# A change to a kernel

A Trainium2 kernel in raw Bass. Each change is traced through the code before it is run; then its result is given, and at the end why.

## The inputs

From the reference program:

~~~python
kernel_name = 'mk_seq_preln_d2_jaxref_r8_55b5d8'
~~~

The reference program's inputs, by name, type and shape:

~~~text
L0_attn_x: float32 [1, 2048, 128]
L0_attn_wqkv: float32 [3072, 128]
L0_attn_wo: float32 [128, 1024]
L0_attn_q_norm_w: float32 [64]
L0_attn_k_norm_w: float32 [64]
L0_ffn_wqkv: float32 [2, 128, 1536]
L0_ffn_q_scale: float32 [2, 64]
L0_ffn_k_scale: float32 [2, 64]
L0_ffn_wo: float32 [2, 512, 128]
L0_ffn_ln_g: float32 [2, 128]
L0_ffn_ln_b: float32 [2, 128]
L0_ffn_w1: float32 [2, 128, 682]
L0_ffn_b1: float32 [2, 682]
L0_ffn_w2: float32 [2, 341, 128]
L0_ffn_b2: float32 [2, 128]
L1_attn_Wq: float32 [128, 1024]
L1_attn_bq: float32 [1024]
L1_attn_Wk: float32 [128, 64]
L1_attn_bk: float32 [64]
L1_attn_Wv: float32 [128, 64]
L1_attn_bv: float32 [64]
L1_attn_Wo: float32 [1024, 128]
L1_attn_bo: float32 [128]
L1_ffn_router_w: float32 [128, 8]
L1_ffn_router_b: float32 [8]
L1_ffn_w1: float32 [8, 128, 512]
L1_ffn_b1: float32 [8, 512]
L1_ffn_w2: float32 [8, 512, 128]
L1_ffn_b2: float32 [8, 128]
~~~

## The kernel

This version passes the check below. Parts that the changes do not touch are left out, as marked.

~~~python
from contextlib import ExitStack
import concourse.bass as bass
from concourse import mybir
import numpy as np
F32 = mybir.dt.float32
F16 = mybir.dt.float16
BF16 = mybir.dt.bfloat16
U32 = mybir.dt.uint32
ACT = mybir.ActivationFunctionType
ALU = mybir.AluOpType
AX_X = mybir.AxisListType.X
P = 128
T = 2048
NT = T // P
C = 128
HEADS = 16
HD = 64
QG = 4
# ... lines 19 to 22 left out
M_UNIT = 64.0
# ... lines 24 to 30 left out
        self.nc, self.stage, self.held = nc, stage, []
# ... lines 32 to 45 left out
def layernorm_stage(nc, ps, x, xn, xnT, ident, stage, loads=(), low=None):
    CH = 4
    with ExitStack() as ctx:
        sem = Sems(nc, ctx, stage)
# ... lines 50 to 55 left out
        rstd_done, const_done, xn_done = sem("rstd_done"), sem("const_done"), sem("xn_done")
# ... lines 57 to 109 left out
def causal_attention_stage(nc, stage, ps, x, xn_h, xn_l, const, WT_h, WT_l, WoD, cosw, sinw, loads=()):
# ... lines 111 to 128 left out
    with ExitStack() as ctx:
        sem = Sems(nc, ctx, stage)
# ... lines 131 to 134 left out
        V = [sb(f"V{n}", [P, NT, HD], F32) for n in range(3)]
# ... lines 136 to 144 left out
        cleared = sem("cleared")
# ... lines 146 to 156 left out
        CLEARED = 7
# ... lines 158 to 501 left out
        def _(pool):
# ... lines 503 to 535 left out
            def fillings():
# ... lines 537 to 548 left out
def opening_stage(nc, ps, stage, const, x, x_in, loads, wqkv, wo2, tabs, normw, xn_h, xn_l, WT_h, WT_l, WoD, cosw, sinw):
# ... lines 550 to 553 left out
    with ExitStack() as ctx:
        sem = Sems(nc, ctx, stage)
# ... lines 556 to 566 left out
        stats_done, mv_done, veps_done, rstd_done, xn_done = (sem(n) for n in ("stats_done", "mv_done", "veps_done", "rstd_done", "xn_done"))
# ... lines 568 to 571 left out
        def destination(n):
# ... lines 573 to 576 left out
            if what == "qkv":
                heads = slice(8 * (f % 2), 8 * (f % 2) + 8)
# ... lines 579 to 620 left out
        def _(dve):
# ... lines 622 to 637 left out
            def tables(a):
                half, scale, w = HD // 2, HD ** -0.5 if a == 0 else 1.0, normw[:, a, :].unsqueeze(1)
                dve.wait_ge(tabs_loaded, TABS_IN)
                for dst, tab, cols, wcols in ((cosw, 0, slice(0, HD), slice(0, HD)),
                                              (sinw, 1, slice(0, half), slice(half, HD)),
                                              (sinw, 1, slice(half, HD), slice(0, half))):
                    nc.vector.scalar_tensor_tensor(
                        out=dst[:, a, :, cols], in0=tabs[:, tab, :, cols], scalar=scale,
                        in1=w[:, :, wcols].to_broadcast([P, NT, wcols.stop - wcols.start]),
                        op0=ALU.mult, op1=ALU.mult).then_inc(tabled, 1)
# ... lines 648 to 663 left out
        def _(pool):
            pool.memset(const["ones"][:], 1.0).then_inc(filled, 1)
# ... lines 666 to 669 left out
            for g in range(GROUPS):
                cols = slice(QG * g, QG * g + QG)
                pool.wait_ge(mv_done, QG * g + QG)
                pool.tensor_tensor(veps[:, cols], mv[:, cols, 1], const["eps"][:].to_broadcast([P, QG]), ALU.add).then_inc(veps_done, 1)
                pool.wait_ge(veps_done, g + 1)
                pool.tensor_tensor(rstd[:, cols], veps[:, cols], const["minus_half"][:].to_broadcast([P, QG]), ALU.pow).then_inc(rstd_done, 1)
# ... lines 676 to 687 left out
LAYERS = 2
LH = 8
WIN = 64
INNER = LH * HD
HID = C * 4 * 2 // 3
HCH = [(c, min(P, HID - c)) for c in range(0, HID, P)]
def local_stage(nc, stage, ps, x, xf, const, ins, rows, loads=()):
    LAG_S, LAG_O = 2, 4
    RQ, RV, RP = 3, 5, 3
    B_Q, B_K, B_V, B_QT, B_KT, B_S, B_X = 0, 1, 2, 3, 4, 5, 7
    with ExitStack() as ctx:
        sem = Sems(nc, ctx, stage)
        def sb(name, shape, dt):
            return ctx.enter_context(nc.sbuf_tensor(f"{stage}_{name}", shape, dt))
        wqkv = sb("wqkv", [P, 3 * INNER], F32)
        wo = sb("wo", [P, INNER // P, C], F32)
# ... lines 704 to 718 left out
        V = [sb(f"v{n}", [P, INNER], F32) for n in range(RV)]
# ... lines 720 to 738 left out
        stats0, mv0 = sb("stats0", [P, NT, 6], F32), sb("mv0", [P, NT, 2], F32)
        veps0, rstd0 = sb("veps0", [P, NT], F32), sb("rstd0", [P, NT], F32)
        stats0_done, mv0_done, veps0_done = sem("stats0_done"), sem("mv0_done"), sem("veps0_done")
        rstd0_done, xn_done = sem("rstd0_done"), sem("xn_done")
        cleared = sem("cleared")
# ... lines 744 to 750 stand in the diff
        qk_ready, v_ready = sem("qk_ready"), sem("v_ready")
        raw_ready, sq_ready, v_out = sem("raw_ready"), sem("sq_ready"), sem("v_out")
        v_shifted = [sem(f"v_shifted{n}") for n in range(RV)]
# ... lines 754 to 777 left out
        def group_after(tau, lag):
            g, rest = divmod(tau - lag - LAG_O - QG + 1, QG)
            return g if rest == 0 and 0 <= g < GROUPS - 1 else None
# ... lines 781 to 790 stand in the diff
                    sp.dma_start(dst, src).then_inc(loaded, 16)
            with sp.Fori(0, LAYERS) as i:
                sp.wait_ge(cleared, i + 1)
                sp.dma_start(w1[:], ins["L0_ffn_w1"][bass.ds(i, 1)].rearrange("a p n -> (a p) n")).then_inc(f_in, 16)
                for n, (c, m) in enumerate(HCH):
                    sp.dma_start(w2[0:m, n, :], ins["L0_ffn_w2"][bass.ds(i, 1), c:c + m, :].rearrange("a p n -> (a p) n")).then_inc(f_in, 16)
                    for a in range(2):
                        sp.dma_start(b1[0:m, a, n:n + 1], ins["L0_ffn_b1"][bass.ds(i, 1), a * HID + c:a * HID + c + m].rearrange("a p -> p a")).then_inc(f_in, 16)
                sp.dma_start(lng[:], ins["L0_ffn_ln_g"][bass.ds(i, 1)].rearrange("a p -> p a")).then_inc(f_in, 16)
                sp.dma_start(lnb[:], ins["L0_ffn_ln_b"][bass.ds(i, 1)].rearrange("a p -> p a")).then_inc(f_in, 16)
                sp.dma_start(b2[:], ins["L0_ffn_b2"][bass.ds(i, 1)].rearrange("a e -> (a e)").partition_broadcast(P)).then_inc(f_in, 16)
                def shift_input(g):
                    first, end = QG * g, QG * g + QG
                    sp.wait_ge(y_added, i * NT + end)
                    sp.dma_start(h[1:P, first:end, C // 2:C], xf[0:P - 1, first:end, C // 2:C]).then_inc(h_shifted[g], 16)
                    first = max(first, 1)
                    sp.dma_start(h[0:1, first:end, C // 2:C], xf[P - 1:P, first - 1:end - 1, C // 2:C]).then_inc(h_shifted[g], 16)
                for j in range(NT):
                    if group_after(j, 1) is not None:
                        shift_input(group_after(j, 1))
                    sp.wait_ge(v_out, i * NT + j + 1)
                    if j >= RV:
                        sp.wait_ge(o_ready, i * NT + j - RV + 1)
                    sp.dma_start(Vs[j % RV][0:WIN, :], V[max(j - 1, 0) % RV][WIN:P, :]).then_inc(v_shifted[j % RV], 16)
                    sp.dma_start(Vs[j % RV][WIN:P, :], V[j % RV][0:WIN, :]).then_inc(v_shifted[j % RV], 16)
                for g in range(GROUPS):
                    if QG * g + QG + LAG_O >= NT:
# ... lines 818 to 823 stand in the diff
            setup = []
            def then(op):
                setup.append(op)
# ... lines 827 to 829 left out
            pool.memset(h[0:1, 0, C // 2:C], 0.0).then_inc(cleared, 1)
            pool.wait_ge(cleared, 1)
            for g in range(GROUPS):
                cols = slice(QG * g, QG * g + QG)
                pool.wait_ge(mv0_done, QG * g + QG)
                pool.tensor_tensor(veps0[:, cols], mv0[:, cols, 1], const["eps"][:].to_broadcast([P, QG]), ALU.add).then_inc(veps0_done, 1)
                pool.wait_ge(veps0_done, g + 1)
                pool.tensor_tensor(rstd0[:, cols], veps0[:, cols], const["minus_half"][:].to_broadcast([P, QG]), ALU.pow).then_inc(rstd0_done, 1)
# ... lines 838 to 847 left out
            with pool.Fori(0, LAYERS) as i:
                def copy_input(g):
                    pool.wait_ge(y_added, i * NT + QG * g + QG)
                    rows_ = slice(QG * g, QG * g + QG)
                    pool.tensor_tensor(h[:, rows_, 0:C // 2], xf[:, rows_, 0:C // 2],
                                       const["ones"][:].unsqueeze(2).to_broadcast([P, QG, C // 2]), ALU.mult).then_inc(h_copied, 1)
                def deviation(g):
                    pool.wait_ge(mv_ready, i * NT + QG * g + QG)
                    cols = slice(QG * g, QG * g + QG)
                    pool.tensor_tensor(veps[:, cols], mv[:, cols, 1], const["eps"][:].to_broadcast([P, QG]), ALU.add).then_inc(veps_ready, 1)
# ... lines 858 to 860 left out
                for tau in steps():
# ... lines 862 to 866 left out
                    if 0 <= j < NT:
                        pool.wait_ge(rsum_ready, i * NT + j + 1)
                        pool.tensor_tensor(probs[j % RP][:], probs[j % RP][:], rsum[j % 2][:].unsqueeze(2).to_broadcast([P, LH, P]),
                                           ALU.mult).then_inc(p_scaled, 1)
                    j = tau
                    if 0 <= j < NT:
# ... lines 873 to 877 left out
                        pool.tensor_tensor(sq[j % 2][:, :, :, half:HD], raw[j % 2][:, :, :, 0:half],
                                           w[:, 1:4:2, :, half:HD].to_broadcast([P, 2, LH, half]), ALU.mult).then_inc(sinB_ready, 1)
# ... lines 880 to 892 left out
                pool.tensor_tensor(veps[:, 0:1], rstd[:, 0:1], const["ones"][:], ALU.mult).then_inc(cleared, 1)
        @block.tensor
        def _(pe):
            pe.wait_ge(cleared, 1)
            with pe.Fori(0, LAYERS) as i:
# ... lines 898 to 922 left out
                def feed_out(g):
# ... lines 924 to 927 left out
                    for m in range(QG):
                        for n, (c, w) in enumerate(HCH):
# ... lines 930 to 932 left out
                                                  start=(n == 0), stop=(n == NCH - 1))
                    mm.then_inc(f_ready, 1)
                for tau in steps():
# ... lines 936 to 942 stand in the diff
                        ht = hT[:, j * P:(j + 1) * P]
                        nc.tensor.matmul(ps[:, B_Q, :], ht, wqkv[:, 0:INNER], start=True, stop=True)
                        nc.tensor.matmul(ps[:, B_K, :], ht, wqkv[:, INNER:2 * INNER], start=True, stop=True).then_inc(qk_ready, 1)
# ... lines 946 to 971 left out
                    if 0 <= j < NT:
# ... lines 973 to 975 left out
                        nc.tensor.matmul(ps[:, B_V, :], ht, wqkv[:, 2 * INNER:3 * INNER], start=True, stop=True).then_inc(v_ready, 1)
# ... lines 977 to 1014 left out
                    if 0 <= j < NT:
                        if j == 0:
                            pe.wait_ge(cleared, i + 1)
# ... lines 1018 to 1021 left out
                        pe.wait_ge(xn_done, j + 1)
                        nc.tensor.transpose(ps[:, B_X, 0:P], xf[:, j, :], const["ident"][:]).then_inc(xT_turned, 1)
# ... lines 1024 to 1029 stand in the diff
                    if tau == NT + 1:
                        hidden(0, 0)
                for g in range(1, GROUPS + 1):
# ... lines 1033 to 1039 left out
        def _(act):
            act.wait_ge(cleared, 1)
            with act.Fori(0, LAYERS) as i:
# ... lines 1043 to 1051 left out
                for tau in steps():
                    j = tau
                    if 0 <= j < NT:
# ... lines 1055 to 1057 left out
                        nc.scalar.activation(raw[j % 2][:], ps[:, B_Q:B_K + 1, :].rearrange("p a (k e) -> p a k e", e=HD), ACT.Copy).then_inc(raw_ready, 1)
# ... lines 1059 to 1066 left out
                    if 0 <= j < NT:
                        act.wait_ge(pT_turned, i * NT + j + 1)
                        nc.scalar.activation(pT[j % 2][:, 0:4, :], ps[:, B_S, :].rearrange("p (k n) -> p k n", n=P), ACT.Copy).then_inc(pT_outA, 1)
# ... lines 1070 to 1081 left out
                    if 0 <= j < NT:
                        act.wait_ge(o_ready, i * NT + j + 1)
                        nc.scalar.activation(oT[j % 2][:], ps[:, B_X, :].rearrange("p (k n) -> p k n", n=P), ACT.Copy).then_inc(o_out, 1)
# ... lines 1085 to 1090 left out
                    if 0 <= j < NT:
# ... lines 1092 to 1095 left out
                        nc.scalar.activation(V[j % RV][:], ps[:, B_V, :], ACT.Copy).then_inc(v_out, 1)
                    j = tau + 1
                    if 0 <= j < NT:
                        act.wait_ge(xT_turned, i * NT + j + 1)
                        nc.scalar.activation(hT[0:C // 2, j * P:(j + 1) * P], ps[0:C // 2, B_X, 0:P], ACT.Copy)
                        nc.scalar.activation(hT[C // 2:C, j * P + 1:(j + 1) * P + 1], ps[C // 2:C, B_X, 0:P], ACT.Copy).then_inc(xT_out, 1)
# ... lines 1102 to 1113 left out
        def _(dve):
            half = HD // 2
            def table(n):
                a, part = divmod(n, 3)
                w = qks[:, a, :].unsqueeze(1)
                if part == 0:
                    op = nc.vector.tensor_tensor(wtab[:, 2 * a], tab[:, 2 * a], w.to_broadcast([P, NT, HD]), ALU.mult)
                else:
                    to, of = slice((part - 1) * half, part * half), slice((2 - part) * half, (3 - part) * half)
# ... lines 1123 to 1139 stand in the diff
            with dve.Fori(0, LAYERS) as i:
                dve.wait_ge(tabled, i * 6 + 6)
                def statistics(g):
                    dve.wait_ge(h_copied, i * GROUPS + g + 1)
                    dve.wait_ge(h_shifted[g], i * 32 + 32)
                    for t in range(QG * g, QG * g + QG):
                        nc.vector.bn_stats(stats[:, t, :], h[:, t, :]).then_inc(stats_ready, 1)
                def aggregates(g):
                    for t in range(QG * g, QG * g + QG):
                        nc.vector.bn_aggr(mv[:, t, :], stats[:, t, :]).then_inc(mv_ready, 1)
# ... lines 1150 to 1158 left out
                def product(g, n):
# ... lines 1160 to 1164 left out
                    nc.vector.scalar_tensor_tensor(out=hh[g % 2][n][0:w, :], in0=ps[0:w, hidden_bank(u, 0), :], scalar=b1[0:w, 0, n:n + 1],
                                                   in1=gl[u % 2][0:w, :], op0=ALU.add, op1=ALU.mult).then_inc(hh_ready, 1)
# ... lines 1167 to 1172 left out
                for tau in steps():
# ... lines 1174 to 1186 left out
                    if 0 <= j < NT:
# ... lines 1188 to 1191 left out
                        nc.vector.tensor_tensor(qk[j % RQ][:], raw[j % 2][:], w[:, 0:4:2].to_broadcast([P, 2, LH, HD]), ALU.mult).then_inc(cos_ready, 1)
# ... lines 1193 to 1212 left out
                    if 0 <= j < NT:
                        dve.wait_ge(rot_ready, i * NT + j + 1)
                        dve.wait_ge(rinv_ready, i * NT + j + 1)
                        nc.vector.tensor_tensor(qk[j % RQ][:].rearrange("p a k e -> p (a k) e"), qk[j % RQ][:].rearrange("p a k e -> p (a k) e"),
                                                rinv[j % 2][:].unsqueeze(2).to_broadcast([P, 2 * LH, HD]), ALU.mult).then_inc(qk_scaled, 1)
                    j = tau - LAG_O
                    if 0 <= j < NT:
                        dve.wait_ge(y_ready, i * NT + j + 1)
                        dve.wait_ge(xn_done, j + 1)
                        nc.vector.tensor_tensor(xf[:, j, :], ps[:, B_QT, 0:C], xf[:, j, :], ALU.add).then_inc(y_added, 1)
# ... lines 1223 to 1225 left out
                    if 0 <= j < NT:
# ... lines 1227 to 1230 left out
                        nc.vector.tensor_tensor(sq[j % 2][:, :, :, 0:half], raw[j % 2][:, :, :, half:HD],
                                                w[:, 1:4:2, :, 0:half].to_broadcast([P, 2, LH, half]), ALU.mult).then_inc(sinA_ready, 1)
                        nc.vector.tensor_scalar(ssc[j % 2][:], ss[j % 2][:], 1e-24, 0.0, ALU.max, ALU.add).then_inc(ssc_ready, 1)
                feed_add(0)
                for g in range(1, GROUPS):
# ... lines 1236 to 1239 left out
                    if g == 1:
                        statistics(GROUPS - 1)
                        dve.wait_ge(stats_ready, i * NT + NT)
                        dve.wait_ge(f_in, i * F_IN + F_IN)
# ... lines 1244 to 1254 stand in the diff
    QW = QG * P
    HEAD = (slice(0, HQ * P), slice(HQ * P, QW))
    RING = NT
# ... lines 1258 to 1262 left out
    with ExitStack() as ctx:
        sem = Sems(nc, ctx, stage)
        def sb(name, shape, dt):
            return ctx.enter_context(nc.sbuf_tensor(f"{stage}_{name}", shape, dt))
# ... lines 1267 to 1270 left out
        oT = [sb(f"oT{n}", [P, HQ * P], F32) for n in range(2)]
        ones = sb("ones", [P, HD], F32)
        negm = [sb(f"negm{n}", [P, QG], F32) for n in range(2)]
# ... lines 1274 to 1280 stand in the diff
        st_ready, probs_ready, pv_done = sem("st_ready"), sem("probs_ready"), sem("pv_done")
        added = {who: sem(f"added_{who}") for who in ("pool", "dve")}
        merged, o_out = sem("merged"), sem("o_out")
        den_ready, rden_ready, o_scaled, y_ready, y_added = sem("den_ready"), sem("rden_ready"), sem("o_scaled"), sem("y_ready"), sem("y_added")
        CLEARED = 6
# ... lines 1286 to 1288 left out
        @block.tensor
        def _(pe):
            def queries(u):
# ... lines 1292 to 1297 stand in the diff
                    nc.tensor.matmul(bank, w_h, xn_h[:, rows], start=True, stop=False)
                    nc.tensor.matmul(bank, w_h, xn_l[:, rows], start=False, stop=False)
                    mm = nc.tensor.matmul(bank, w_l, xn_h[:, rows], start=False, stop=True)
                mm.then_inc(q_made, 1)
            def for_maximum(u, m):
# ... lines 1303 to 1306 left out
                cols = slice(m * P, (m + 1) * P)
                for c in range(NT // CHUNK):
                    keys = slice(c * CHUNK * P, (c + 1) * CHUNK * P)
                    half, k = ((slice(0, HD), k_hl), (slice(HD, P), k_uh))[c % 2]
# ... lines 1311 to 1316 left out
                    mm = nc.tensor.transpose(rows[0:2, m * P:(m + 1) * P], m2[u % 2][:, m, :], ident16[:])
                mm.then_inc(m2_turned, 1)
            def scores(u, kt):
# ... lines 1320 to 1325 stand in the diff
                nc.tensor.matmul(out, k_uh[:, k], q_ml[u % 4][:], start=False, stop=True).then_inc(st_ready, 1)
            def values(u, r):
                if r == 0:
                    wait(pe, o_out, u)
                pe.wait_ge(probs_ready, NT * u + 4 * r + 4)
                for kt in range(4 * r, 4 * r + 4):
                    for a in range(2):
                        mm = nc.tensor.matmul(ps[a * HD:(a + 1) * HD, OB, HEAD[0]], V[:, kt, :], pT[kt % RING][:, HEAD[a]],
                                              start=(kt == 0), stop=(kt == NT - 1))
                mm.then_inc(pv_done, 1)
            def denominator(u):
# ... lines 1337 to 1339 left out
                for a in range(2):
                    mm = nc.tensor.matmul(ps[a * HD:(a + 1) * HD, XB, HEAD[0]], ones[:], acc["dve"][u % 2][:, HEAD[a]], start=True, stop=True)
                mm.then_inc(den_ready, 1)
            def output(u):
                pe.wait_ge(o_scaled, u + 1)
                for m in range(HQ):
# ... lines 1346 to 1352 stand in the diff
            queries(1)
            turn_maximum(0)
            for_maximum(1, 0)
# ... lines 1356 to 1380 left out
        def _(act):
# ... lines 1382 to 1386 left out
            def maximum_row(u):
                act.wait_ge(m2_turned, u + 1)
                nc.scalar.activation(q_ml[u % 4][0:2, :], ps[:, MX, :].bitcast(F16)[0:2, 0:QW], ACT.Copy).then_inc(m2_out, 1)
# ... lines 1390 to 1396 left out
            def values_out(u):
                act.wait_ge(pv_done, 4 * u + 4)
                wait(act, y_ready, u - 1)
                nc.scalar.activation(oT[u % 2][:], ps[:, OB, HEAD[0]], ACT.Copy).then_inc(o_out, 1)
            act.wait_ge(cleared, CLEARED)
# ... lines 1402 to 1419 left out
        def _(dve):
# ... lines 1421 to 1424 left out
            def split_maximum(u):
                dve.wait_ge(m_taken, QG * u + QG)
                wait(dve, m2_turned, u - 1)
                nc.vector.tensor_tensor(m2[u % 2][:, :, 0], negm[u % 2][:], unit[:].to_broadcast([P, QG]), ALU.mult).then_inc(m_hi, 1)
                dve.wait_ge(m_hi, u + 1)
                nc.vector.scalar_tensor_tensor(out=m2[u % 2][:, :, 1], in0=negm[u % 2][:], scalar=1 / M_UNIT, in1=m2[u % 2][:, :, 0],
                                               op0=ALU.mult, op1=ALU.subtract).then_inc(m2_ready, 1)
# ... lines 1432 to 1453 left out
            def invert(u):
# ... lines 1455 to 1459 left out
                nc.vector.tensor_tensor(oT[u % 2][:], oT[u % 2][:], rden[:], ALU.mult).then_inc(o_scaled, 1)
            def output(u):
                rows = x[:, HQ * (u // PAIRS):HQ * (u // PAIRS) + HQ, :]
                dve.wait_ge(y_ready, u + 1)
                if u == 0:
# ... lines 1465 to 1474 stand in the diff
                for r in range(4):
                    if is_unit(u + 1):
                        maximum(u + 1, r)
# ... lines 1478 to 1489 left out
                        add(u, 1)
                        add(u, 2)
                    if r == 3 and is_unit(u - 1):
# ... lines 1493 to 1501 stand in the diff
                for n in range(ADDS["pool"]):
                    a, b = POOL_TILES[n], POOL_TILES[n + 1]
                    pool.wait_ge(probs_ready, NT * u + b + 1)
                    if n == 0:
                        wait(pool, merged, u - 1)
                        first = pT[a]
                    else:
# ... lines 1509 to 1515 stand in the diff
        def sb(name, shape, dt):
            return ctx.enter_context(nc.sbuf_tensor(f"{stage}_{name}", shape, dt))
        stats, mv = sb("stats", [P, NT, 6], F32), sb("mv", [P, NT, 2], F32)
        veps, rstd = sb("veps", [P, NT], F32), sb("rstd", [P, NT], F32)
        xn = sb("xn", [P, NT, C], F32)
# ... lines 1521 to 1527 stand in the diff
        def rows(g):
            return slice(QG * g, QG * g + QG)
        @block.vector
        def _(dve):
            def add(g):
                nc.vector.tensor_tensor(x[:, rows(g)], x[:, rows(g)], y[:, rows(g)], ALU.add).then_inc(x_added, 1)
            def statistics(g):
                dve.wait_ge(x_added, g + 1)
                for t in range(QG * g, QG * g + QG):
                    nc.vector.bn_stats(stats[:, t, :], x[:, t, :]).then_inc(stats_done, 1)
                for t in range(QG * g, QG * g + QG):
                    dve.wait_ge(stats_done, t + 1)
                    nc.vector.bn_aggr(mv[:, t, :], stats[:, t, :]).then_inc(mv_done, 1)
            def normed(g):
                dve.wait_ge(rstd_done, g + 1)
                dve.wait_ge(mv_done, QG * g + QG)
                for t in range(QG * g, QG * g + QG):
                    nc.vector.tensor_scalar(xn[:, t, :], x[:, t, :], mv[:, t, 0:1], rstd[:, t:t + 1], ALU.subtract, ALU.mult).then_inc(xn_done, 1)
            def low_rows(g):
                cols = slice(g * QG * P, (g + 1) * QG * P)
                dve.wait_ge(xn_hi, g + 1)
                nc.vector.tensor_tensor(xn_l[:, cols], ps[:, TURN_BANK + g % 2, :], xn_h[:, cols], ALU.subtract).then_inc(xn_low, 1)
            def low(g):
                cols = slice(g * QG * P, (g + 1) * QG * P)
                dve.wait_ge(k_out, 3 * g + 3)
                nc.vector.tensor_tensor(k_hl[HD:P, cols], kf[g % 2][HD:P], k_uh[HD:P, cols], ALU.subtract).then_inc(k_low, 1)
            def values(n):
                dve.wait_ge(v_ready, n + 1)
                nc.vector.tensor_tensor(V[:, 8 * n:8 * n + 8, :], ps[:, V_BANK + n, :].rearrange("p (t e) -> p t e", e=HD),
                                        bv[:].unsqueeze(1).to_broadcast([P, 8, HD]), ALU.add).then_inc(v_done, 1)
# ... lines 1558 to 1572 left out
            values(1)
            dve.wait_ge(v_done, 2)
            dve.wait_ge(k_low, GROUPS)
# ... lines 1576 to 1600 stand in the diff
                pe.wait_ge(xn_done, QG * g + QG)
                wait(pe, xnT_out, g - 1)
                wait(pe, xn_low, g - 1)
# ... lines 1604 to 1606 left out
            def keys(g):
                pe.wait_ge(xnT_out, g + 1)
                wait(pe, k_out, 3 * (g - 1))
                nc.tensor.matmul(ps[:, K_BANK + g % 2, :], wkd[:].rearrange("p a e -> p (a e)"), xnT[:, g * QG * P:(g + 1) * QG * P],
                                 start=True, stop=True).then_inc(k_ready, 1)
            def values(g):
                for t in range(QG * g, QG * g + QG):
                    mm = nc.tensor.matmul(ps[:, V_BANK + t // 8, t % 8 * HD:(t % 8 + 1) * HD], xnT[:, t * P:(t + 1) * P], wv[:],
# ... lines 1615 to 1625 left out
        def _(act):
            def turned_out(g):
                act.wait_ge(turned, g + 1)
                nc.scalar.activation(xnT[:, g * QG * P:(g + 1) * QG * P], ps[:, TURN_BANK + g % 2, :], ACT.Copy).then_inc(xnT_out, 1)
                nc.scalar.activation(xn_h[:, g * QG * P:(g + 1) * QG * P], ps[:, TURN_BANK + g % 2, :], ACT.Copy).then_inc(xn_hi, 1)
            def keys_out(g):
                bank, cols = ps[:, K_BANK + g % 2, :], slice(g * QG * P, (g + 1) * QG * P)
                act.wait_ge(k_ready, g + 1)
                act.wait_ge(padded, 2)
                wait(act, k_low, g - 1)
                nc.scalar.activation(k_uh[HD:P, cols], bank[HD:P], ACT.Identity, bias=bks[HD:P], scale=HD ** -0.5).then_inc(k_out, 1)
# ... lines 1637 to 1642 stand in the diff
                if g > 0:
# ... lines 1644 to 1649 stand in the diff
W_UNIT = 64.0
def experts_stage(nc, stage, ps, x, xnT, const, ins, pre, out):
    HB = QG * P
# ... lines 1653 to 1656 left out
    with ExitStack() as ctx:
        sem = Sems(nc, ctx, stage)
        def sb(name, shape, dt):
            return ctx.enter_context(nc.sbuf_tensor(f"{stage}_{name}", shape, dt))
# ... lines 1661 to 1674 left out
        w_in = [sem(f"w_in{n}") for n in range(2)]
# ... lines 1676 to 1690 left out
        def _(sp):
            for e in range(2, EXPERTS):
                n = e % 2
                sp.wait_ge(w_split, 2 * (e - 1))
                sp.dma_start(w1[n][:], ins["L1_ffn_w1"][e]).then_inc(w_in[n], 16)
                sp.dma_start(w2[n][:], ins["L1_ffn_w2"][e].rearrange("(k p) n -> p k n", p=P)).then_inc(w_in[n], 16)
            for g in range(GROUPS):
                sp.wait_ge(y_added, adds_with(STEPS - GROUPS + g))
                sp.dma_start(out[0, g * HB:(g + 1) * HB, :].rearrange("(t p) c -> p t c", p=P), x[:, QG * g:QG * g + QG, :]).then_inc(stored, 16)
            sp.wait_ge(stored, 16 * GROUPS)
# ... lines 1701 to 1794 left out
        def _(dve):
# ... lines 1796 to 1847 left out
            for n in range(2):
                dve.wait_ge(hot_ready, n + 1)
                nc.vector.tensor_tensor(hot[n][:], hot[n][:], g12[:, :, n:n + 1].to_broadcast([P, NT, EXPERTS]), ALU.mult).then_inc(hot_weighted, 1)
# ... lines 1851 to 1853 left out
            nc.vector.tensor_scalar(gates_u[:], gates[:], 1 / W_UNIT, 0.0, ALU.mult, ALU.add).then_inc(gates_u_ready, 1)
# ... lines 1855 to 1862 left out
        def _(pool):
            def split(e):
                n = e % 2
                if e >= 2:
                    pool.wait_ge(w_in[n], 32 * (e // 2))
                    pool.wait_ge(y_ready, GROUPS * (e - 1))
                for f, (w, (w_h, w_l)) in enumerate(((w1[n][:], w1_hl[n]), (w2[n][:].rearrange("p k c -> p (k c)"), w2_hl[n]))):
# ... lines 1870 to 1873 left out
                    pool.tensor_tensor(w, w, unit[:].to_broadcast([P, FF]), ALU.mult).then_inc(w_scaled, 1)
                    pool.wait_ge(w_scaled, 2 * e + f + 1)
                    pool.tensor_tensor(w_h, w, const["ones"][:].to_broadcast([P, FF]), ALU.mult).then_inc(w_hi, 1)
                    pool.wait_ge(w_hi, 2 * e + f + 1)
                    pool.tensor_tensor(w_l, w, w_h, ALU.subtract).then_inc(w_split, 1)
# ... lines 1879 to 1886 left out
def build(nc, ins, out):
    with ExitStack() as ctx:
        def sb(name, shape, dt, c=ctx):
            return c.enter_context(nc.sbuf_tensor(name, shape, dt))
        ps = ctx.enter_context(nc.psum_tensor("ps", [P, 8, 512], F32))
        x = sb("x", [P, NT, C], F32)
        const = {"ident": sb("ident", [P, P], F32), "identb": sb("identb", [P, P], BF16),
                 "ident16": sb("ident16", [P, P], F16), "mask": sb("mask", [P, P], BF16),
                 "minus_half": sb("minus_half", [P, 1], F32), "ones": sb("ones", [P, 1], F32),
                 "eps": sb("eps", [P, 1], F32), "mask_all": sb("mask_all", [P, P], BF16)}
        ident = const["ident"]
        with ExitStack() as layers:
            xpos = sb("xpos", [P, 4, NT, HD], F32, layers)
            with ExitStack() as c0:
# ... lines 1901 to 1904 left out
                xn_h, xn_l = sb("xn_h", [C, T], F16, c0), sb("xn_l", [C, T], F16, c0)
                with ExitStack() as c1:
                    wqkv = sb("wqkv", [P, 3 * HEADS * HD // P, C], F32, c1)
# ... lines 1908 to 1919 left out
            wq_h, wq_l = sb("wq_h", [C, HEADS, 2, HD], F16, layers), sb("wq_l", [C, HEADS, 2, HD], F16, layers)
            WoP = sb("WoP", [P, HEADS // 2, C], F32, layers)
            wkd = sb("wkd", [C, 2, HD], F32, layers)
            wv = sb("wv", [C, HD], F32, layers)
            bkd = sb("bkd", [P, 1], F32, layers)
            bv = sb("bv", [P, HD], F32, layers)
            bq = sb("bq", [P, HEADS, 1], F32, layers)
            bo = sb("bo", [P, C], F32, layers)
            loads1 = [(wv[:], ins["L1_attn_Wv"]), (bv[:], ins["L1_attn_bv"].partition_broadcast(P)),
                      (bo[:], ins["L1_attn_bo"].partition_broadcast(P)),
                      (WoP[:], ins["L1_attn_Wo"].rearrange("(n p) c -> p n c", p=P))]
            for a in range(2):
                rows = slice(a * HD, (a + 1) * HD)
                loads1 += [(wkd[:, a, :], ins["L1_attn_Wk"]),
                           (bkd[rows, :], ins["L1_attn_bk"].unsqueeze(1)),
                           (bq[rows, :, 0], ins["L1_attn_bq"].rearrange("(h e) -> e h", e=HD))]
            with ExitStack() as c0:
                xf = sb("xf", [P, NT, C], F32, c0)
                wq = sb("wq", [C, HEADS, HD], F32, c0)
                loads1.append((wq[:], ins["L1_attn_Wq"].rearrange("c (h e) -> c h e", e=HD)))
                local_stage(nc, "loc", ps, x, xf, const, ins, {"xpos": xpos}, loads=loads1)
                bks = sb("bks", [P, 1], F32, c0)
                k_hl, k_uh = sb("k_hl", [P, T], F16, c0), sb("k_uh", [P, T], F16, c0)
                V = sb("V", [P, NT, HD], F32, c0)
# ... lines 1944 to 1951 stand in the diff
                   "w2": [sb(f"moe_w2_{n}", [P, FCH, C], F32, c0) for n in range(2)],
                   "b1": sb("moe_b1", [P, EXPERTS, FCH], F32, c0), "b2": sb("moe_b2", [EXPERTS, C], F32, c0),
                   "rw": sb("moe_rw", [C, EXPERTS], F32, c0), "rb": sb("moe_rb", [P, EXPERTS], F32, c0)}
            with ExitStack() as c1:
                xn = sb("xn3", [P, NT, C], F32, c1)
                loads3 = [(pre["rw"][:], ins["L1_ffn_router_w"]), (pre["rb"][:], ins["L1_ffn_router_b"].partition_broadcast(P)),
                          (pre["b2"][:], ins["L1_ffn_b2"])]
                for n in range(2):
                    loads3 += [(pre["w1"][n][:], ins["L1_ffn_w1"][n]),
                               (pre["w2"][n][:], ins["L1_ffn_w2"][n].rearrange("(k p) n -> p k n", p=P))]
                loads3 += [(pre["b1"][:, e, :], ins["L1_ffn_b1"][e].rearrange("(k p) -> p k", p=P)) for e in range(EXPERTS)]
                layernorm_stage(nc, ps, x, xn, xnT, ident, "ln3", loads=loads3)
            experts_stage(nc, "moe", ps, x, xnT, const, ins, pre, out)
# ... lines 1965 to 1990 left out
def kernel(**inputs):
# ... lines 1992 to 1997 left out
    ins = {name: nc.dram_tensor(name, a.shape, mybir.dt.from_np(a.dtype), kind="ExternalInput").ap()
# ... lines 1999 to 2003 left out
~~~

## The check

Each version is built for the chip and then run in the instruction-level simulator with its race detector on. The run must end, and the outputs must be finite and agree with the reference within bounds. A version can fail by a data race, a semaphore race, a deadlock, NaN or inf, wrong values, a read of memory that it has not written, or a refusal by the build. The simulator fills memory that was never written with NaN and refuses most reads of bytes that still belong to an earlier tile.

## Change 1, to the kernel above

~~~diff
--- before.py
+++ after.py
@@ -744,7 +744,7 @@
         masked = sem("masked")
         MASKED = 2 + 2 * 2 * 2 + 1
         loaded = sem("loaded")
-        w_in = sem("w_in")
+        w_in, wo_in = sem("w_in"), sem("wo_in")
         f_in = sem("f_in")
         tabled = sem("tabled")
         xT_turned, xT_out = sem("xT_turned"), sem("xT_out")
@@ -781,10 +781,10 @@
         @block.sync
         def _(sp):
             def attention_weights(layer):
+                sp.dma_start(wqkv[:], ins["L0_ffn_wqkv"][layer].rearrange("a p n -> (a p) n")).then_inc(w_in, 16)
                 sp.dma_start(qks[:, 0, :], ins["L0_ffn_q_scale"][layer].rearrange("a e -> (a e)").partition_broadcast(P)).then_inc(w_in, 16)
                 sp.dma_start(qks[:, 1, :], ins["L0_ffn_k_scale"][layer].rearrange("a e -> (a e)").partition_broadcast(P)).then_inc(w_in, 16)
-                sp.dma_start(wqkv[:], ins["L0_ffn_wqkv"][layer].rearrange("a p n -> (a p) n")).then_inc(w_in, 16)
-                sp.dma_start(wo[:], ins["L0_ffn_wo"][layer].rearrange("a (k p) n -> p (a k) n", p=P)).then_inc(w_in, 16)
+                sp.dma_start(wo[:], ins["L0_ffn_wo"][layer].rearrange("a (k p) n -> p (a k) n", p=P)).then_inc(wo_in, 16)
             attention_weights(slice(0, 1))
             with nc.allow_non_contiguous_dma(reason="some are biases, a few KB"):
                 for dst, src in loads:
@@ -818,6 +818,7 @@
                         shift_input(g)
                 attention_weights(bass.ds(i * -1 + (LAYERS - 1), 1))
             sp.wait_ge(loaded, 16 * len(loads))
+            sp.wait_ge(wo_in, 16 * (LAYERS + 1))
         F_IN = 16 * (1 + NCH * 3 + 3)
         @block.gpsimd
         def _(pool):
@@ -936,7 +937,7 @@
                     j = tau
                     if 0 <= j < NT:
                         if j == 0:
-                            pe.wait_ge(w_in, i * 64 + 64)
+                            pe.wait_ge(w_in, i * 48 + 48)
                         pe.wait_ge(xT_out, i * NT + j + 1)
                         if j > 0:
                             pe.wait_ge(raw_ready, i * NT + j)
@@ -1024,6 +1025,8 @@
                     j = tau - LAG_O
                     if 0 <= j < NT:
                         pe.wait_ge(o_out, i * NT + j + 1)
+                        if j == 0:
+                            pe.wait_ge(wo_in, i * 16 + 16)
                         for k in range(INNER // P):
                             mm = nc.tensor.matmul(ps[:, B_QT, 0:C], oT[j % 2][:, k, :], wo[:, k, :], start=(k == 0), stop=(k == INNER // P - 1))
                         mm.then_inc(y_ready, 1)
@@ -1123,17 +1126,25 @@
                     op = nc.vector.tensor_tensor(wtab[:, 2 * a + 1, :, to], tab[:, 2 * a + 1, :, to],
                                                  w[:, :, of].to_broadcast([P, NT, half]), ALU.mult)
                 op.then_inc(tabled, 1)
-            for t in range(NT):
-                nc.vector.bn_stats(stats0[:, t, :], x[:, t, :]).then_inc(stats0_done, 1)
-            for t in range(NT):
-                dve.wait_ge(stats0_done, t + 1)
-                nc.vector.bn_aggr(mv0[:, t, :], stats0[:, t, :]).then_inc(mv0_done, 1)
-            dve.wait_ge(mv0_done, NT)
-            for t in range(NT):
-                if t % QG == 0:
-                    dve.wait_ge(rstd0_done, t // QG + 1)
-                nc.vector.tensor_scalar(xf[:, t, :], x[:, t, :], mv0[:, t, 0:1], rstd0[:, t:t + 1], ALU.subtract, ALU.mult).then_inc(xn_done, 1)
-            dve.wait_ge(w_in, 64)
+            def input_statistics(g):
+                for t in range(QG * g, QG * g + QG):
+                    nc.vector.bn_stats(stats0[:, t, :], x[:, t, :]).then_inc(stats0_done, 1)
+                for t in range(QG * g, QG * g + QG):
+                    dve.wait_ge(stats0_done, t + 1)
+                    nc.vector.bn_aggr(mv0[:, t, :], stats0[:, t, :]).then_inc(mv0_done, 1)
+            def input_normed(g):
+                dve.wait_ge(rstd0_done, g + 1)
+                dve.wait_ge(mv0_done, QG * g + QG)
+                for t in range(QG * g, QG * g + QG):
+                    nc.vector.tensor_scalar(xf[:, t, :], x[:, t, :], mv0[:, t, 0:1], rstd0[:, t:t + 1], ALU.subtract, ALU.mult).then_inc(xn_done, 1)
+            input_statistics(0)
+            input_statistics(1)
+            for g in range(2):
+                input_normed(g)
+                input_statistics(g + 2)
+            input_normed(2)
+            input_normed(3)
+            dve.wait_ge(w_in, 48)
             for n in range(6):
                 table(n)
             dve.wait_ge(cleared, 1)
@@ -1244,11 +1255,12 @@
                         dve.wait_ge(f_added, i * GROUPS + 1)
                         nc.vector.tensor_tensor(xf[:, 0], xf[:, 0], b2[:], ALU.add).then_inc(b2_added, 1)
                         aggregates(GROUPS - 1)
-                    dve.wait_ge(w_in, i * 64 + 128)
-                    table(2 * g - 2)
-                    table(2 * g - 1)
                     feed_add(g)
-def shared_attention_stage(nc, stage, ps, x, xn_h, xn_l, const, wq_h, wq_l, bq, bo, WoP, k_hl, k_uh, V):
+                    if g >= 2:
+                        dve.wait_ge(w_in, i * 48 + 96)
+                        for n in range(3 * g - 6, 3 * g - 3):
+                            table(n)
+def shared_attention_stage(nc, stage, ps, x, xn_h, xn_l, const, wq, wq_h, wq_l, bq, bo, WoP, k_hl, k_uh, V):
     PAIRS = HEADS // 2
     HQ = QG // 2
     UNITS = NT // HQ * PAIRS
@@ -1274,7 +1286,8 @@
         m2 = [sb(f"m2{n}", [P, QG, 2], F16) for n in range(2)]
         rden = sb("rden", [P, HQ * P], F32)
         unit = sb("unit", [P, 1], F32)
-        cleared, bo_added = sem("cleared"), sem("bo_added")
+        cleared, bo_added, wq_low = sem("cleared"), sem("bo_added"), sem("wq_low")
+        PART = HEADS // 4
         q_made, q_hi, q_low = sem("q_made"), sem("q_hi"), sem("q_low")
         m_ready, m_taken, m_hi, m2_ready = sem("m_ready"), sem("m_taken"), sem("m_hi"), sem("m2_ready")
         m2_turned, m2_out = sem("m2_turned"), sem("m2_out")
@@ -1292,6 +1305,8 @@
                 g, pair = divmod(u, PAIRS)
                 wait(pe, y_added, u - 3)
                 wait(pe, q_low, u)
+                if u < PAIRS:
+                    pe.wait_ge(wq_low, 2 * pair // PART + 1)
                 for a in range(2):
                     bank, rows = ps[:, XB, HEAD[a]], slice(g * HQ * P, (g + 1) * HQ * P)
                     w_h, w_l = (w[:, 2 * pair + a].rearrange("p a e -> p (a e)") for w in (wq_h, wq_l))
@@ -1320,6 +1335,8 @@
                 if kt == 0:
                     pe.wait_ge(m2_out, u + 1)
                     pe.wait_ge(q_low, u + 1)
+                    if u == 0:
+                        pe.wait_ge(cleared, CLEARED)
                 wait(pe, probs_ready, NT * u + kt - 1)
                 out, k = ps[:, ST + kt % 2, :], slice(kt * P, (kt + 1) * P)
                 nc.tensor.matmul(out, k_hl[:, k], q_hh[u % 4][:], start=True, stop=False)
@@ -1346,7 +1363,6 @@
                     mm = nc.tensor.matmul(ps[:, XB, m * P:(m + 1) * P], oT[u % 2][:, m * P:(m + 1) * P], WoP[:, u % PAIRS, :],
                                           start=True, stop=True)
                 mm.then_inc(y_ready, 1)
-            pe.wait_ge(cleared, CLEARED)
             queries(0)
             for m in range(QG):
                 for_maximum(0, m)
@@ -1465,10 +1481,10 @@
                     dve.wait_ge(bo_added, 1)
                 wait(dve, y_added, u)
                 nc.vector.tensor_tensor(rows, ps[:, XB, HEAD[0]].rearrange("p (t c) -> p t c", c=C), rows, ALU.add).then_inc(y_added, 1)
-            dve.wait_ge(cleared, CLEARED)
             low(0)
             for m in range(QG):
                 maximum(0, m)
+            dve.wait_ge(cleared, CLEARED)
             split_maximum(0)
             low(1)
             for u in range(UNITS + 1):
@@ -1493,9 +1509,16 @@
                         output(u - 1)
         @block.gpsimd
         def _(pool):
+            def low_weights(n):
+                heads = slice(n * PART, (n + 1) * PART)
+                pool.tensor_tensor(wq_l[:, heads], wq[:, heads].unsqueeze(2).to_broadcast([C, PART, 2, HD]), wq_h[:, heads], ALU.subtract)\
+                    .then_inc(wq_low, 1)
+            low_weights(0)
             fillings = [(unit[:], 1 / M_UNIT), (ones[:], 1.0)] + [(t[0:HD, :], 0.0) for t in q_ml]
             for n, (part, value) in enumerate(fillings):
                 pool.memset(part, value).then_inc(cleared, 1)
+            for n in range(1, HEADS // PART):
+                low_weights(n)
             pool.tensor_tensor(x[:], x[:], bo[:].unsqueeze(1).to_broadcast([P, NT, C]), ALU.add).then_inc(bo_added, 1)
             for u in range(UNITS):
                 mine = acc["pool"][u % 2]
@@ -1509,7 +1532,7 @@
                         pool.wait_ge(added["pool"], ADDS["pool"] * u + n)
                         first = mine
                     pool.tensor_tensor(mine[:], first[:], pT[b][:], ALU.add).then_inc(added["pool"], 1)
-def shared_weights_stage(nc, ps, stage, x, y, xnT, xn_h, xn_l, const, wq, wq_h, wq_l, wkd, bkd, bks, wv, bv, k_hl, k_uh, V):
+def shared_weights_stage(nc, ps, stage, x, y, xnT, xn_h, xn_l, const, wq, wq_h, wkd, bkd, bks, wv, bv, k_hl, k_uh, V):
     TURN_BANK, K_BANK, V_BANK = 0, 2, 4
     with ExitStack() as ctx:
         sem = Sems(nc, ctx, stage)
@@ -1521,7 +1544,7 @@
         kf = [sb(f"kf{n}", [P, QG * P], F32) for n in range(2)]
         x_added, stats_done, mv_done, veps_done = sem("x_added"), sem("stats_done"), sem("mv_done"), sem("veps_done")
         rstd_done, xn_done, turned, xnT_out = sem("rstd_done"), sem("xn_done"), sem("turned"), sem("xnT_out")
-        xn_hi, xn_low, wq_hi, wq_low = sem("xn_hi"), sem("xn_low"), sem("wq_hi"), sem("wq_low")
+        xn_hi, xn_low, wq_hi = sem("xn_hi"), sem("xn_low"), sem("wq_hi")
         padded, k_ready, k_out, k_low = sem("padded"), sem("k_ready"), sem("k_out"), sem("k_low")
         v_ready, v_done, scaled = sem("v_ready"), sem("v_done"), sem("scaled")
         block = ctx.enter_context(nc.Block())
@@ -1576,25 +1599,17 @@
             dve.wait_ge(xn_low, GROUPS)
         @block.gpsimd
         def _(pool):
-            fillings = [(k_uh[0:HD, :], 0.0), (k_uh[0:2, :], M_UNIT)]
-            for n, (place, value) in enumerate(fillings):
-                pool.memset(place, value).then_inc(padded, 1)
-                pool.wait_ge(padded, n + 1)
             for g in range(GROUPS):
                 cols = rows(g)
                 pool.wait_ge(mv_done, QG * g + QG)
                 pool.tensor_tensor(veps[:, cols], mv[:, cols, 1], const["eps"][:].to_broadcast([P, QG]), ALU.add).then_inc(veps_done, 1)
                 pool.wait_ge(veps_done, g + 1)
                 pool.tensor_tensor(rstd[:, cols], veps[:, cols], const["minus_half"][:].to_broadcast([P, QG]), ALU.pow).then_inc(rstd_done, 1)
-            PART = HEADS // 4
-            shape = [C, PART, 2, HD]
-            for n in range(HEADS // PART):
-                heads = slice(n * PART, (n + 1) * PART)
-                twice = wq[:, heads].unsqueeze(2).to_broadcast(shape)
-                pool.tensor_tensor(wq_h[:, heads], twice, const["ones"][:].unsqueeze(1).unsqueeze(1).to_broadcast(shape), ALU.mult).then_inc(wq_hi, 1)
-                pool.wait_ge(wq_hi, n + 1)
-                pool.tensor_tensor(wq_l[:, heads], twice, wq_h[:, heads], ALU.subtract).then_inc(wq_low, 1)
-            pool.wait_ge(wq_low, HEADS // PART)
+                if g == 1:
+                    fillings = [(k_uh[0:HD, :], 0.0), (k_uh[0:2, :], M_UNIT)]
+                    for n, (place, value) in enumerate(fillings):
+                        pool.memset(place, value).then_inc(padded, 1)
+                        pool.wait_ge(padded, n + 1)
         @block.tensor
         def _(pe):
             def turn(g):
@@ -1637,6 +1652,9 @@
                 nc.scalar.activation(kf[g % 2][HD:P], bank[HD:P], ACT.Identity, bias=bks[HD:P], scale=HD ** -0.5).then_inc(k_out, 1)
                 nc.scalar.activation(k_hl[0:HD, cols], bank[0:HD], ACT.Identity, bias=bks[0:HD], scale=HD ** -0.5).then_inc(k_out, 1)
             nc.scalar.activation(bks[:], bkd[:], ACT.Copy, scale=HD ** -0.5).then_inc(scaled, 1)
+            for n in range(2):
+                heads = slice(n * HEADS // 2, (n + 1) * HEADS // 2)
+                nc.scalar.activation(wq_h[:, heads], wq[:, heads].unsqueeze(2).to_broadcast([C, HEADS // 2, 2, HD]), ACT.Copy).then_inc(wq_hi, 1)
             act.wait_ge(scaled, 1)
             for g in range(GROUPS):
                 turned_out(g)
@@ -1644,6 +1662,7 @@
                     keys_out(g - 1)
             keys_out(GROUPS - 1)
             act.wait_ge(k_out, 3 * GROUPS)
+            act.wait_ge(wq_hi, 2)
 EXPERTS = 8
 FF = 512
 FCH = FF // P
@@ -1944,8 +1963,8 @@
                 xn_h, xn_l = sb("xn_h2", [C, T], F16, c0), sb("xn_l2", [C, T], F16, c0)
                 with ExitStack() as c1:
                     xnT = sb("xnT2", [C, T], F32, c1)
-                    shared_weights_stage(nc, ps, "kv", x, xf, xnT, xn_h, xn_l, const, wq, wq_h, wq_l, wkd, bkd, bks, wv, bv, k_hl, k_uh, V)
-                shared_attention_stage(nc, "at1", ps, x, xn_h, xn_l, const, wq_h, wq_l, bq, bo, WoP, k_hl, k_uh, V)
+                    shared_weights_stage(nc, ps, "kv", x, xf, xnT, xn_h, xn_l, const, wq, wq_h, wkd, bkd, bks, wv, bv, k_hl, k_uh, V)
+                shared_attention_stage(nc, "at1", ps, x, xn_h, xn_l, const, wq, wq_h, wq_l, bq, bo, WoP, k_hl, k_uh, V)
         with ExitStack() as c0:
             xnT = sb("xnT3", [C, T], F32, c0)
             pre = {"w1": [sb(f"moe_w1_{n}", [C, FF], F32, c0) for n in range(2)],
~~~

### Trace

**Step 1: the hunks in order.**
- `wo_in` is created. `w_in` now counts three loads (wqkv, two qks rows), and wo counts on `wo_in`.
- SP ends with `wo_in >= 48`. PE waits `w_in >= i*48+48` at j == 0, and `wo_in >= i*16+16` before the first output product.
- The DVE prologue (stats0, mv0, xf) runs per group. The table wait becomes 48.
- At a layer's end, the tables move after `feed_add(g)` for g = 2 and 3, three each.
- The attention stage takes `wq`, makes `wq_l` on Pool with `wq_low`, and moves its `cleared` waits.
- The weights stage makes `wq_h` on ACT, drops `wq_l`, and moves the `k_uh` fills behind g == 1. The calls match the new signatures.

**Step 2: counts of `w_in` and `wo_in`.** `attention_weights` runs once before the loop and once per layer, so three times. `w_in` reaches 48, 96, 144; `wo_in` reaches 16, 32, 48. PE waits 48 then 96, and 16 then 32. DVE waits 48, then 96 and 144 at the layer ends. SP waits 16*(2+1) = 48. All are reachable, and each is the full total of the loads issued so far. Partial increments from a mixed pair of loads therefore cannot satisfy one.

**Step 3: can the next batch's increments meet an earlier wait?** SP issues the second batch only after `v_out` reaches 16 and after `shift_input(3)`, whose wait is `y_added >= 16`. PE passed `w_in >= 48` and `wo_in >= 16` before producing the first `y_ready`, and `y_added` depends on that. DVE passed 48 before its loop. The third batch waits for `y_added >= 32`, which DVE produces after its wait for 96 in layer 0. The waits and later increments are ordered.

**Step 4: overwriting wo, wqkv and qks.** The last wo read is the product for j = 15. It increments `y_ready`; DVE increments `y_added`; SP waits for that before the load. The wqkv reads end at `v_ready`, then `v_out`. For qks, layer 1's DVE body begins with `dve.wait_ge(tabled, i * 6 + 6)`, meaning 12, so the table reads are finished before any layer 1 `y_added`.

**Step 5: table coverage.** `range(3 * g - 6, 3 * g - 3)` gives 0,1,2 at g = 2 and 3,4,5 at g = 3: six in all, matching the wait. In layer 0, `tabled` goes from 6 to 12. The wtab readers of that layer feed q and k, hence y, hence the `y_added` that gates the load which the table waits for. Pool's `sinB_ready` writes are also upstream of its own token's result. The WAR is closed by that chain.

**Step 6: are the last tables left open at the stage's end?** In layer 1 DVE's final instructions are now tables 3 to 5, where `feed_add(3)` used to be last. No printed wait follows with `tabled >= 18`. If another engine waits on the final feed, that no longer covers these three. The wtab bytes go to later tensors such as `xn_h` or `xnT`. Whether the block exit waits for each engine's completion is not printed, and neither are Pool's closing lines 880 to 892 nor the semaphore holder's lines 32 to 45. The Trainium skill does not say what a block's exit does. This remains a residual risk and not a shown race.

**Step 7: prologue by groups.** DVE does stats 0 and 1, normed 0, stats 2, normed 1, stats 3, normed 2, normed 3. Pool group g waits `mv0_done >= 4g+4`; `input_normed(g)` waits `rstd0_done >= g+1` and its own aggregates. Group 0 needs only mv0 4, already issued. Group 3 needs 16, issued before normed 3. `xn_done` still rises in token order 0 to 15, so PE's `xn_done >= j+1` means the same tile. No cycle arises.

**Step 8: moved `k_uh` fills against a deadlock.** ACT's `keys_out(0)` needs `padded >= 2`, which follows Pool's g = 1 work and thus `mv_done >= 8`. The loop runs `turned_out(0)`, `turned_out(1)`, `keys_out(0)`. `turned_out(1)` already requires xn for group 1, which requires `rstd_done >= 2`, issued just before the fills. So the new dependency adds only the fills. The two overlapping memsets keep the intermediate `pool.wait_ge(padded, n + 1)`. The ACT writes are at HD:P, away from rows 0:HD.

**Step 9: `wq_h` on ACT.** Slices are heads 0:8 and 8:16. The input is [128, 8, 2, 64] with a zero step, three free dims, and all operands are in SBUF. Copy of fp32 to fp16 replaces multiplication by one. wq was loaded in the local stage, where SP waits for `loaded`, and it lives in c0. ACT ends with `wq_hi >= 2`, so the following stage reads finished bytes.

**Step 10: `wq_l` on Pool.** PART = 4, four parts. PE waits `2 * pair // PART + 1`: pairs 0,1 give 1; 2,3 give 2; 7 gives 4. Heads 2*pair and 2*pair+1 always lie in one part. Units 0 to 7 cover all pairs, and later units follow them on PE. Pool's dtypes are unchanged, no PSUM operand appears, and no earlier consumer of `wq_l` remains in the weights stage.

**Step 11: does moving `cleared` expose q_ml, unit or ones?** The fills still number 2 + 4 = 6. `queries` and `for_maximum` name no filled tile in the visible lines. PE waits for 6 before `scores(0, 0)`, ahead of the `ones` read in `denominator`. ACT still waits before its first evacuation. DVE waits before `split_maximum(0)`, the reader of `unit`. The body of `low` is unprinted; its `q_low` product depends on ACT's query copies, which follow ACT's own wait on `cleared`. Pool's fills depend on nothing from PE or DVE, so no cycle forms.

**Step 12: weighing.** Counts, reuse orders and the new producer chains close. The riskiest new access is PE's early read of `wq_l`, closed by `pe.wait_ge(wq_low, 2 * pair // PART + 1)`. What stays open is the unwaited tail of tables in step 6; if it failed, it would show as a race across stages. The forecast is a pass.

Verdict before the run: it passes the check (chance of passing: 80 in 100).

### Result

The version passed the check.

## Why change 1 passed

A near version failed with a semaphore race:

~~~text
SemaphoreRace: Pool (I-19199) clears semaphore 109:loc_wo_in from 48 to 0 but is not ordered after these increments of it, which may then land after it:
  SP (I-16141) (incremented it to 48)
~~~

From that version to this one:

~~~diff
--- before.py
+++ after.py
@@ -819,4 +819,5 @@
                 attention_weights(bass.ds(i * -1 + (LAYERS - 1), 1))
             sp.wait_ge(loaded, 16 * len(loads))
+            sp.wait_ge(wo_in, 16 * (LAYERS + 1))
         F_IN = 16 * (1 + NCH * 3 + 3)
         @block.gpsimd
~~~

The easiest place to break was the end of `wo_in`. `attention_weights` runs three times, once before the loop and once per layer, so `wo_in` ends at 48. PE waits only for `i * 16 + 16`, that is 16 and 32, so nobody consumes the third increment. Before the change, wo counted on `w_in`, where DVE's last `dve.wait_ge(w_in, i * 64 + 128)` reached 192, the total of all twelve loads. Now `dve.wait_ge(w_in, i * 48 + 96)` reaches 144 and covers only wqkv and the two qks rows. The line that closes the gap is `sp.wait_ge(wo_in, 16 * (LAYERS + 1))`.

The near version differs by exactly that line. Its message says Pool clears `loc_wo_in` from 48 to 0 and is not ordered after SP's DMA that incremented it to 48. The rule comes from the message: a clear must be ordered after every earlier increment of its semaphore. A DMA completes apart from its queue, and the DMA page names the full semaphore count as the proof that its data has landed. Without the wait, the last write into `wo` would also be unconfirmed when its bytes pass to later tensors; that consequence is not run.

On a chip. No chip run of this version is shown, and a pass in the simulator leaves that open.

The trace in hindsight. The forecast was right. Step 2 counted the deciding values: `wo_in` reaches 48, PE waits 16 and 32, and "SP waits 16*(2+1) = 48". It took that wait only as reachable and as a full total. It did not say that SP's wait is the sole cover for the third load, or that a clear follows; step 12 named the read of `wq_l` as riskiest instead. Step 6 rested on unprinted block-exit and closing lines, and the pass settles its doubt about the last tables for this checker only. Step 11 rested on unprinted lines for `low` and ACT's query copies.

To carry over. When one load is split off a shared semaphore onto a new one, compare the new semaphore's final count with the highest wait on it. A last prefetch that no engine consumes, with no later DMA behind it on SP's queue, still needs a wait for the full count before the semaphore is cleared.
